# DLRM tower with embedding lookups, pairwise products and a three-layer network

A Trainium2 kernel in raw Bass, and a series of changes to it. Each change is traced through the code, then its result is given.

The batch of 2048 samples is handled as 16 tiles of 128. The 17 small fields are looked up with one-hot matmuls on the tensor engine over tables held in SBUF as three BF16 parts, and the 15 large fields are gathered from DRAM by indirect DMAs that gpsimd issues into `emb`. The vector engine picks the small rows out of PSUM and multiplies pairs of fields into `prod`. The tensor engine sums and transposes most of those products into `Z_BANK`, transposes the sums that the vector engine makes of the rest, and runs the three layers, while the scalar engine builds one-hots, copies embeddings into `E_BANK` and applies most of the activations. The engines work in software-pipelined windows over the tiles, ordered by hand-written semaphore counts such as `made`, `landed`, `looked`, `picked` and `summed`.

## The inputs

The reference program's inputs, by name, type and shape:

~~~text
dense_ctx: float32 [2048, 16]
ids: int32 [2048, 32]
tbl_0: float32 [12500, 16]
tbl_1: float32 [1000, 16]
tbl_2: float32 [1250, 16]
tbl_3: float32 [1000, 16]
tbl_4: float32 [1000, 16]
tbl_5: float32 [12500, 16]
tbl_6: float32 [1250, 16]
tbl_7: float32 [125000, 16]
tbl_8: float32 [125000, 16]
tbl_9: float32 [12500, 16]
tbl_10: float32 [12500, 16]
tbl_11: float32 [1000, 16]
tbl_12: float32 [1250, 16]
tbl_13: float32 [125000, 16]
tbl_14: float32 [1250, 16]
tbl_15: float32 [125000, 16]
tbl_16: float32 [1250, 16]
tbl_17: float32 [125000, 16]
tbl_18: float32 [1000, 16]
tbl_19: float32 [1250, 16]
tbl_20: float32 [1250, 16]
tbl_21: float32 [1250, 16]
tbl_22: float32 [1250, 16]
tbl_23: float32 [1000, 16]
tbl_24: float32 [1000, 16]
tbl_25: float32 [1250, 16]
tbl_26: float32 [12500, 16]
tbl_27: float32 [125000, 16]
tbl_28: float32 [12500, 16]
tbl_29: float32 [125000, 16]
tbl_30: float32 [125000, 16]
tbl_31: float32 [125000, 16]
W_top1: float32 [512, 512]
b_top1: float32 [512]
W_top2: float32 [512, 256]
b_top2: float32 [256]
W_top3: float32 [256, 1]
~~~

## The kernel

This version passes the check below. Parts that the changes do not touch are left out, as marked.

~~~python
from contextlib import ExitStack
import concourse.bass as bass
from concourse import mybir
P = 128
B, F, D = 2048, 32, 16
N_DENSE, H1, H2 = 16, 512, 256
N_PAIRS = F * (F - 1) // 2
TILES = B // P
CHUNKS = (N_PAIRS + N_DENSE) // P
LAST = N_PAIRS - (CHUNKS - 1) * P
F32 = mybir.dt.float32
BF16 = mybir.dt.bfloat16
F16 = mybir.dt.float16
I32 = mybir.dt.int32
U8 = mybir.dt.uint8
ALU = mybir.AluOpType
ACT = mybir.ActivationFunctionType
AX = mybir.AxisListType
VOCABS = [12500, 1000, 1250, 1000, 1000, 12500, 1250, 125000, 125000, 12500, 12500, 1000, 1250, 125000, 1250, 125000,
          1250, 125000, 1000, 1250, 1250, 1250, 1250, 1000, 1000, 1250, 12500, 125000, 12500, 125000, 125000, 125000]
SMALL = [f for f in range(F) if VOCABS[f] == 1250] + [f for f in range(F) if VOCABS[f] == 1000]
LARGE = [f for f in range(F) if f not in SMALL]
FIELDS = SMALL + LARGE
S = len(SMALL)
TENS = sum(VOCABS[f] == 1250 for f in SMALL)
EIGHTS = S - TENS
ROWS = 125
CANDS = [VOCABS[f] // ROWS for f in SMALL]
CAND_AT = [sum(CANDS[:i]) for i in range(S + 1)]
N_CANDS = CAND_AT[S]
SLOTS = max(CANDS)
FAR = -2.0 ** 126
ROUNDS = [(0, 3), (3, 3), (6, 2), (8, 2), (10, 4), (14, 3)]
PARTS = 3
SUB = 16
EVEN = ROWS // 16 * 16
STRETCHES = [(0, 9), (9, 8)]
TURNED = 4
GROUPS = [7, 5, 3]
GROUP_AT = [S + sum(GROUPS[:g]) for g in range(len(GROUPS) + 1)]
RUN = 5
SHIFTS = (S - 1) // 2
CIRCLES = [(GROUPS[0] - 1) // 2, (GROUPS[1] - 1) // 2, 0]
SMALL_PLACE = SHIFTS
PLACES = [SHIFTS + GROUP_AT[g] + sum(CIRCLES[:g + 1]) for g in range(len(GROUPS))]
N_PLACES = SHIFTS + F + sum(CIRCLES)
PAIR_AT = [0, S * SHIFTS]
for g_, n_ in enumerate(GROUPS):
    PAIR_AT.append(PAIR_AT[-1] + n_ * GROUP_AT[g_])
    PAIR_AT.append(PAIR_AT[-1] + n_ * (n_ - 1) // 2)
TURN_SUMS = 3
SUM_AT = TURN_SUMS * P
N_SUMS = N_PAIRS - SUM_AT
LAST_PIECES = [(1, 0, 3), (1, 3, 2), (2, 0, 1), (2, 1, 1), (2, 2, 1)]
def mlp_input_rows():
    rows = []
    def pair(i, j):
        a, b = sorted((FIELDS[i], FIELDS[j]))
        rows.append(a * (2 * F - a - 1) // 2 + b - a - 1)
    for k in range(SHIFTS, 0, -1):
        for i in range(S):
            pair(i, (i - k) % S)
    for a, n, circle in zip(GROUP_AT, GROUPS, CIRCLES):
        for j in range(a, a + n):
            for i in range(a):
# ... lines 66 to 74 left out
    assert sorted(rows) == list(range(N_PAIRS))
    return rows + list(range(N_PAIRS, N_PAIRS + N_DENSE))
def runs_of(fields):
    runs = []
    for pos, f in enumerate(fields):
        if runs and runs[-1][1] + runs[-1][2] == f:
            runs[-1][2] += 1
        else:
            runs.append([pos, f, 1])
    return runs
def dlrm_tower(nc, dense, ids, small_ids, ids_dram, tables, w1, b1, w2, b2, w3, out):
    with ExitStack() as ctx:
        def sb(name, shape, dt=F32):
            return ctx.enter_context(nc.sbuf_tensor(name, shape, dt))
        def sem(name):
            return ctx.enter_context(nc.semaphore(name))
        emb = sb("emb", [P, TILES, N_PLACES * D])
        idx = sb("idx", [P, TILES, F], I32)
        tab = sb("tab", [ROWS, N_CANDS * D])
        parts = sb("parts", [ROWS, PARTS, N_CANDS * D], BF16)
        ids_flat = sb("ids_flat", [P, S, SUB], I32)
        groups_int = sb("groups_int", [P, S, SUB], I32)
        groups_u8 = sb("groups_u8", [P, S, SUB], U8)
        gids = sb("gids", [P, 2, S * P], U8)
        distance = sb("distance", [ROWS, S * P], BF16)
        onehot = sb("onehot", [ROWS, 2, S, P], BF16)
        row_int = sb("row_int", [P, 1], I32)
        row = sb("row", [P, 1])
        minus_row = sb("minus_row", [P, 1])
        row_ten_int = sb("row_ten_int", [P, 1], I32)
        row_ten = sb("row_ten", [P, 1])
        one = sb("one", [P, 1])
        scrap = sb("scrap", [P, 1])
        cand_int = sb("cand_int", [P, SLOTS], I32)
        field_int = sb("field_int", [P, TENS, SLOTS], I32)
        place_int = sb("place_int", [P, TENS * SLOTS], I32)
# ... lines 111 to 114 left out
        far_eight = sb("far_eight", [P, EIGHTS * D * CANDS[TENS]], BF16)
        tenth = sb("tenth", [P, TILES, F], I32)
        of_ten = sb("of_ten", [P, TILES, F])
        of_eight = sb("of_eight", [P, TILES, F], I32)
        mask = sb("mask", [P, TILES, S * SLOTS], BF16)
        named_ten = sb("named_ten", [P, B], BF16)
        named_eight = sb("named_eight", [P, B], BF16)
# ... lines 122 to 134 left out
        bank = ctx.enter_context(nc.psum_tensor("bank", [P, 8, 512], F32))
        Z_BANK, E_BANK, H1_BANK, H2_BANK, LOOK_BANK = 0, 2, 3, 5, 6
        Y_COL = 2 * P
        END_H1_BANK, END_H2_BANK = (3, 4, 6, 7), (5, 0)
        CAND_BANK, CAND_COL = 3, 400
        WAKE_BANK, WAKES = 5, 12
        TURN_BANK = [(6, 7), (3, 4), (5, 3), (4, 5)]
# ... lines 142 to 153 left out
        others_steps = sem("others_steps")
        groups_steps = sem("groups_steps")
        groups_stored = sem("groups_stored")
        gids_loaded = [sem(f"gids_loaded{i}") for i in range(2)]
        cand_steps = sem("cand_steps")
        masks_made = sem("masks_made")
        awake = sem("awake")
        mask_turned = sem("mask_turned")
        named_made = sem("named_made")
        tab_loaded = [sem(f"tab_loaded{i}") for i in range(len(ROUNDS))]
        tab_copied = sem("tab_copied")
        first_rest = sem("first_rest")
        second_part = sem("second_part")
        parts_made = sem("parts_made")
        first_onehot = sem("first_onehot")
        distance_made = sem("distance_made")
        onehot_made = sem("onehot_made")
        looked = sem("looked")
        picked = sem("picked")
        wrapped = sem("wrapped")
        landed = [[sem(f"landed{g}_{i}") for i in range(2)] for g in range(len(GROUPS))]
        last_landed = [sem(f"last_landed{i}") for i in range(len(LAST_PIECES))]
        e_copied = sem("e_copied")
        made = sem("made")
        last_made = sem("last_made")
        summed = sem("summed")
        z_summed = sem("z_summed")
        z_copied = sem("z_copied")
        h1_ready = sem("h1_ready")
        h1_done = sem("h1_done")
        h1_end = sem("h1_end")
        h2_ready = sem("h2_ready")
        h2_done = sem("h2_done")
        h2_end = sem("h2_end")
        y_ready = sem("y_ready")
        y_copied = sem("y_copied")
        stored = sem("stored")
        dense_v = dense.rearrange("(t p) m -> p t m", p=P)
        scratch = ids_dram[0:1, :, :].rearrange("k f b -> (k f b)").bitcast(U8)
        def cols_of(r):
            first, n = ROUNDS[r]
            return slice(CAND_AT[first] * D, CAND_AT[first + n] * D)
        def width_of(r):
            first, n = ROUNDS[r]
            return (CAND_AT[first + n] - CAND_AT[first]) * D
        def emb_at(t, place, n):
            return emb[:, bass.ds(t, 1), place * D:(place + n) * D]
        def strided(a, dims):
            return bass.AP(tensor=a.tensor, offset=a.offset, ap=[a.ap[0]] + dims)
        SMALL_STEP, GROUP0_STEP, CIRCLE0_STEP, GROUP1_STEP, CIRCLE1_STEP, BANK_STEP, LAST_STEP = range(7)
        GROUP_STEPS = [GROUP0_STEP, GROUP1_STEP, BANK_STEP]
        STEPS = 7
        COPIES = 3
        LAST_TILE = TILES - 1
        def steps_done(t, step):
            return STEPS * t + step + 1
        def copies_done(t, copy):
            return COPIES * t + copy + 1
        def chunks_done(t, c):
            return CHUNKS * t + c + 1
        SUMS = 2
        def sums_done(t, k):
            return SUMS * t + k + 1
        def rounds_done(t, r):
            return len(ROUNDS) * t + r + 1
        def stretches_done(t, k):
            return len(STRETCHES) * (t - 1) + k + 1
        block = ctx.enter_context(nc.Block())
        def load_tables(eng, r, skip=0, count=None):
            first, n = ROUNDS[r]
            for i in range(first + skip, first + (count or n)):
                rows = tables[SMALL[i]].rearrange("(p x) d -> p (x d)", x=CANDS[i])
                at = slice(CAND_AT[i] * D, CAND_AT[i + 1] * D)
                eng.dma_start(tab[0:EVEN, at], rows[0:EVEN, :]).then_inc(tab_loaded[r], 16)
                eng.dma_start(tab[EVEN:ROWS, at], rows[EVEN:ROWS, :]).then_inc(tab_loaded[r], 16)
        @block.sync
        def _(sp):
            sp.dma_start(ids_flat[:], small_ids.rearrange("f (p n) -> p f n", n=SUB)).then_inc(flat_loaded, 16)
            load_tables(sp, 0)
            def load_gids(t):
                sp.dma_start(gids[:, t % 2, :], scratch[t * S * P:(t + 1) * S * P].rearrange("(o x) -> o x", o=1)
                             .to_broadcast([P, S * P])).then_inc(gids_loaded[t % 2], 16)
            def load_dense(t):
                sp.dma_start(z_last[:, t % 2, N_SUMS:N_SUMS + N_DENSE], dense_v[:, t, :]
                             ).then_inc(dense_loaded[t % 2], 16)
            sp.wait_ge(groups_steps, 4)
            sp.dma_start(scratch[0:S * B].rearrange("(p x) -> p x", p=P), groups_u8[:].rearrange("p f n -> p (f n)")
                         ).then_inc(groups_stored, 16)
            load_tables(sp, 2)
            load_tables(sp, 4, 0, 2)
            sp.wait_ge(groups_stored, 16)
            load_gids(0)
            load_tables(sp, 4, 2)
            load_tables(sp, 5)
            load_gids(1)
            load_dense(0)
            load_dense(1)
            sp.dma_start(w1_sb[:], w1.rearrange("(c p) n -> p c n", p=P)).then_inc(w_loaded, 16)
            sp.dma_start(w2_sb[:], w2.rearrange("(c p) n -> p c n", p=P)).then_inc(w_loaded, 16)
            sp.dma_start(w3_sb[:], w3).then_inc(w_loaded, 16)
            sp.dma_start(b1_sb[:], b1).then_inc(w_loaded, 16)
            sp.dma_start(b2_sb[:], b2).then_inc(w_loaded, 16)
            sp.wait_ge(first_onehot, 1)
            load_gids(2)
            for t in range(2, TILES):
                if t + 1 < TILES:
                    sp.wait_ge(distance_made, stretches_done(t - 1, len(STRETCHES) - 1))
                    load_gids(t + 1)
                sp.wait_ge(summed, chunks_done(t - 2, CHUNKS - 1))
                load_dense(t)
            out_row = out.rearrange("b o -> o b")
            sp.wait_ge(y_copied, TILES)
            sp.dma_start(out_row[:, 0:LAST_TILE * P], y[:, 0:LAST_TILE * P]).then_inc(stored, 16)
            sp.wait_ge(y_copied, TILES + 1)
            sp.dma_start(out_row[:, LAST_TILE * P:B], y[:, LAST_TILE * P:B]).then_inc(stored, 16)
            sp.wait_ge(stored, 32)
        @block.gpsimd
        def _(pool):
            nc.gpsimd.iota(row_int[:], pattern=[[1, 1]], base=0, channel_multiplier=1).then_inc(iotas_made, 1)
            nc.gpsimd.iota(cand_int[:], pattern=[[1, SLOTS]], base=0, channel_multiplier=0).then_inc(iotas_made, 1)
            nc.gpsimd.iota(field_int[:], pattern=[[1, TENS], [0, SLOTS]], base=0, channel_multiplier=0
                           ).then_inc(iotas_made, 1)
            nc.gpsimd.iota(place_int[:], pattern=[[1, TENS * SLOTS]], base=0, channel_multiplier=0
                           ).then_inc(iotas_made, 1)
            nc.gpsimd.memset(ident[:], 0.0).then_inc(ident_zeroed, 1)
            pool.wait_ge(ident_zeroed, 1)
            nc.gpsimd.affine_select(out=ident[:], in_=ident[:], compare_op=ALU.not_equal, fill=1.0, base=0,
                                    pattern=[[-1, P]], channel_multiplier=1).then_inc(ident_ready, 1)
            pool.wait_ge(first_ids_loaded, 16)
            for t in range(TILES):
                if t == 1:
                    pool.wait_ge(ids_loaded, 16)
                for g, n in enumerate(GROUPS):
                    if t >= 2:
                        pool.wait_ge(made, steps_done(t - 2, GROUP_STEPS[g]))
                    for i in range(n):
                        f = FIELDS[GROUP_AT[g] + i]
                        at = (PLACES[g] + i) * D
                        done = landed[g][t % 2]
                        if t == LAST_TILE:
                            for k, (group, first, count) in enumerate(LAST_PIECES):
                                if group == g and first <= i < first + count:
                                    done = last_landed[k]
                        nc.gpsimd.indirect_dma_start(
                            emb[:, t, at:at + D], None, tables[f],
                            bass.IndirectOffsetOnAxis(ap=idx[:, t, f:f + 1], axis=0)
                        ).then_inc(done, 16)
                        place = GROUP_AT[g] + i - S
                        if t < LAST_TILE and place % RUN == RUN - 1:
                            pool.wait_ge(done, 16 * (t // 2 * n + i + 1))
        @block.vector
        def _(dve):
            nc.vector.memset(one[:], 1.0).then_inc(ones_made, 1)
            nc.vector.memset(y[:, 0:1], 0.0).then_inc(y_copied, 1)
            nc.vector.memset(y[:, 1:2], 0.0).then_inc(h1_done, 2)
            dve.wait_ge(iotas_made, 4)
            nc.vector.tensor_copy(row[:], row_int[:]).then_inc(row_steps, 1)
            nc.vector.tensor_scalar(minus_row[:], row_int[:], -1.0, None, ALU.mult).then_inc(consts_made, 1)
            nc.vector.tensor_copy(bank[:, CAND_BANK, CAND_COL:CAND_COL + SLOTS], cand_int[:]).then_inc(consts_made, 1)
            nc.vector.tensor_scalar(row_ten_int[:], row_int[:], 6554, None, ALU.mult).then_inc(row_steps, 1)
            dve.wait_ge(row_steps, 2)
            nc.vector.tensor_scalar(row_ten_int[:], row_ten_int[:], 16, None, ALU.logical_shift_right
                                    ).then_inc(row_steps, 1)
            dve.wait_ge(row_steps, 3)
# ... lines 318 to 328 left out
                                      strided(others[:], [[SLOTS, fields], [0, D], [1, n]])).then_inc(others_steps, 1)
            dve.wait_ge(ident_ready, 1)
            nc.vector.tensor_copy(ident_bf[:], ident[:]).then_inc(ident_bf_ready, 1)
            dve.wait_ge(flat_loaded, 16)
            nc.vector.tensor_scalar(groups_int[:, 0:TENS, :], ids_flat[:, 0:TENS, :], 6554, None, ALU.mult
                                    ).then_inc(groups_steps, 1)
            nc.vector.tensor_scalar(groups_int[:, TENS:S, :], ids_flat[:, TENS:S, :], 3, None,
                                    ALU.logical_shift_right).then_inc(groups_steps, 1)
            dve.wait_ge(groups_steps, 2)
            nc.vector.tensor_scalar(groups_int[:, 0:TENS, :], groups_int[:, 0:TENS, :], 16, None,
                                    ALU.logical_shift_right).then_inc(groups_steps, 1)
            dve.wait_ge(groups_steps, 3)
            nc.vector.tensor_copy(groups_u8[:], groups_int[:]).then_inc(groups_steps, 1)
            def candidates(first, end, steps):
                tiles = slice(first, end)
                nc.vector.tensor_scalar(tenth[:, tiles, :], idx[:, tiles, :], 6554, None, ALU.mult
                                        ).then_inc(cand_steps, 1)
                nc.vector.tensor_scalar(of_eight[:, tiles, :], idx[:, tiles, :], 7, None, ALU.bitwise_and)
                dve.wait_ge(cand_steps, steps + 1)
                nc.vector.tensor_scalar(tenth[:, tiles, :], tenth[:, tiles, :], 16, None, ALU.logical_shift_right
                                        ).then_inc(cand_steps, 1)
                dve.wait_ge(cand_steps, steps + 2)
                nc.vector.scalar_tensor_tensor(out=of_ten[:, tiles, :], in0=tenth[:, tiles, :], scalar=-10.0,
                                               in1=idx[:, tiles, :], op0=ALU.mult, op1=ALU.add
                                               ).then_inc(cand_steps, 1)
                dve.wait_ge(cand_steps, steps + 3)
                for at0, fields, cand in ((0, SMALL[0:TENS], of_ten), (TENS, SMALL[TENS:S], of_eight)):
                    for pos, f, count in runs_of(fields):
                        at = (at0 + pos) * SLOTS
                        c = cand[:, tiles, f:f + count]
                        number = bank[:, CAND_BANK, CAND_COL:CAND_COL + SLOTS]
                        nc.vector.tensor_tensor(
                            mask[:, tiles, at:at + count * SLOTS].rearrange("p t (f c) -> p t f c", c=SLOTS),
                            strided(c, [c.ap[1], c.ap[2], [0, SLOTS]]),
                            strided(number, [[0, end - first], [0, count], [1, SLOTS]]), ALU.is_equal
                        ).then_inc(masks_made, 1)
            dve.wait_ge(first_ids_loaded, 16)
# ... lines 366 to 368 left out
            def rest_after_first(r):
                dve.wait_ge(tab_copied, 2 * r + 2)
                left = bank[0:ROWS, r, 0:width_of(r)]
                nc.vector.tensor_tensor(left, left, parts[:, 0, cols_of(r)], ALU.subtract).then_inc(first_rest, 1)
            def third_part(r):
                dve.wait_ge(second_part, r + 1)
                nc.vector.tensor_tensor(parts[:, 2, cols_of(r)], bank[0:ROWS, r, 0:width_of(r)],
                                        parts[:, 1, cols_of(r)], ALU.subtract).then_inc(parts_made, 1)
            def onehot_of_first():
                dve.wait_ge(gids_loaded[0], 16)
                nc.vector.tensor_scalar(onehot[:, 0, :, :].rearrange("p f (j n) -> p f j n", n=SUB),
                                        gids[0:ROWS, 0, :].rearrange("p (j f n) -> p f j n", f=S, n=SUB),
                                        row[0:ROWS, :], None, ALU.is_equal).then_inc(first_onehot, 1)
            def pick(t, r, look_bank=None):
                dve.wait_ge(looked, rounds_done(t, r))
                first, n = ROUNDS[r]
                from_bank = LOOK_BANK + r % 2 if look_bank is None else look_bank
                nc.vector.tensor_reduce(
                    emb_at(t, SMALL_PLACE + first, n).rearrange("p a x -> p (a x)"),
                    bank[:, from_bank, 0:width_of(r)].rearrange("p (x c) -> p x c", c=CANDS[first]),
                    AX.X, ALU.max).then_inc(picked, 1)
            def small_products(t, after=True):
                dve.wait_ge(e_copied, copies_done(t, 0))
                dve.wait_ge(wrapped, t + 1)
                if after:
                    dve.wait_ge(summed, chunks_done(t - 1, 1))
                nc.vector.tensor_tensor(
                    prod[:, 0:PAIR_AT[1] * D].rearrange("p (k x) -> p k x", k=SHIFTS),
                    strided(bank[:, E_BANK, 0:S * D], [[0, SHIFTS], [1, S * D]]),
                    strided(emb_at(t, 0, SHIFTS + S), [[D, SHIFTS], [1, S * D]]), ALU.mult).then_inc(made, 1)
            def group_with_before(t, g, first, n):
                a = GROUP_AT[g]
                at = PAIR_AT[1 + 2 * g] + first * a
                return nc.vector.tensor_tensor(
                    prod[:, at * D:(at + n * a) * D].rearrange("p (j i d) -> p j i d", j=n, d=D),
                    strided(emb_at(t, PLACES[g] + first, n), [[D, n], [0, a], [1, D]]),
                    strided(bank[:, E_BANK, 0:a * D], [[0, n], [D, a], [1, D]]), ALU.mult)
            def circle(t, g):
                a, n, k = GROUP_AT[g], GROUPS[g], CIRCLES[g]
                at = PAIR_AT[2 + 2 * g]
                return nc.vector.tensor_tensor(
                    prod[:, at * D:(at + k * n) * D].rearrange("p (k x) -> p k x", k=k),
                    strided(bank[:, E_BANK, a * D:(a + n) * D], [[0, k], [1, n * D]]),
                    strided(emb_at(t, PLACES[g] - k, k + n), [[D, k], [1, n * D]]), ALU.mult)
            def last_group_inside(t):
                g = len(GROUPS) - 1
                at = PAIR_AT[2 + 2 * g]
                for k in range(1, GROUPS[g]):
                    n = GROUPS[g] - k
                    last = nc.vector.tensor_tensor(
                        prod[:, at * D:(at + n) * D],
                        strided(emb_at(t, PLACES[g], n), [[1, n * D]]),
                        strided(emb_at(t, PLACES[g] + k, n), [[1, n * D]]), ALU.mult)
                    at += n
                return last
            def sum_pairs(t, place, first, end):
                nc.vector.tensor_reduce(z_last[:, place, first - SUM_AT:end - SUM_AT],
                                        prod[:, first * D:end * D].rearrange("p (a d) -> p a d", d=D),
                                        AX.X, ALU.add).then_inc(z_summed, 1)
            def window(t, place, lands, before=1, look=True, last=False):
                small_products(t, before > 0)
                if before == 0:
                    candidates(TURNED, TILES, 3)
                if look:
                    pick(t + 1, 0)
                    pick(t + 1, 1)
                dve.wait_ge(landed[0][place], lands * 16 * GROUPS[0])
                group_with_before(t, 0, 0, GROUPS[0]).then_inc(made, 1)
                if look:
                    pick(t + 1, 2)
                    pick(t + 1, 3)
                dve.wait_ge(e_copied, copies_done(t, 1))
                if before > 0:
                    dve.wait_ge(summed, chunks_done(t - 1, TURN_SUMS - 1))
                    dve.wait_ge(z_summed, sums_done(t - 1, 1))
                circle(t, 0).then_inc(made, 1)
                if last:
                    return
                dve.wait_ge(landed[1][place], lands * 16 * GROUPS[1])
                group_with_before(t, 1, 0, GROUPS[1]).then_inc(made, 1)
                if look:
                    pick(t + 1, 4)
                    pick(t + 1, 5)
                dve.wait_ge(e_copied, copies_done(t, 2))
                circle(t, 1).then_inc(made, 1)
                dve.wait_ge(made, steps_done(t, CIRCLE1_STEP))
                if before > 1:
                    dve.wait_ge(summed, chunks_done(t - 2, CHUNKS - 1))
                sum_pairs(t, place, SUM_AT, PAIR_AT[5])
                dve.wait_ge(landed[2][place], lands * 16 * GROUPS[2])
                group_with_before(t, 2, 0, GROUPS[2]).then_inc(made, 1)
                last_group_inside(t).then_inc(made, 1)
                dve.wait_ge(made, steps_done(t, LAST_STEP))
                sum_pairs(t, place, PAIR_AT[5], N_PAIRS)
            def last_fields(t, place):
                def piece(k):
                    g, first, n = LAST_PIECES[k]
                    dve.wait_ge(last_landed[k], 16 * n)
                    return group_with_before(t, g, first, n)
                row2 = GROUP_AT[2]
                dve.wait_ge(summed, chunks_done(t - 2, CHUNKS - 1))
                piece(0)
                piece(1).then_inc(made, 1)
                dve.wait_ge(e_copied, copies_done(t, 2))
                circle(t, 1)
                piece(2).then_inc(last_made, 1)
                dve.wait_ge(last_made, 1)
                sum_pairs(t, place, SUM_AT, PAIR_AT[5] + row2)
                piece(3)
                piece(4)
                last_group_inside(t).then_inc(last_made, 1)
                dve.wait_ge(last_made, 2)
                sum_pairs(t, place, PAIR_AT[5] + row2, N_PAIRS)
            rest_after_first(0)
            for r in range(len(ROUNDS)):
                if r + 1 < len(ROUNDS):
                    rest_after_first(r + 1)
                third_part(r)
                if r == 2:
                    onehot_of_first()
                if r > 2:
                    pick(0, r - 3, look_bank=r - 3)
            for r in range(len(ROUNDS) - 3, len(ROUNDS)):
                pick(0, r, look_bank=r)
            window(0, 0, 1, before=0)
            window(1, 1, 1, before=1)
            with dve.Fori(0, (TILES - 4) // 2) as j:
                window(2 * j + 2, 0, j + 2, before=2)
                window(2 * j + 3, 1, j + 2, before=2)
            window(TILES - 2, 0, TILES // 2, before=2)
            window(LAST_TILE, 1, TILES // 2, before=2, look=False, last=True)
            last_fields(LAST_TILE, 1)
            t = LAST_TILE
            dve.wait_ge(w_loaded, 80)
            for k, n in enumerate((1, 3)):
                dve.wait_ge(h1_ready, 4 * t + n + 1)
                nc.vector.tensor_scalar(h1T[:, n, :], bank[:, END_H1_BANK[n], 0:P], b1_sb[:, n:n + 1], 0.0,
                                        ALU.add, ALU.max).then_inc(h1_end, 1)
            dve.wait_ge(h2_ready, t + 2)
            nc.vector.tensor_scalar(h2T[:, 1, :], bank[:, END_H2_BANK[1], 0:P], b2_sb[:, 1:2], 0.0,
                                    ALU.add, ALU.max).then_inc(h2_end, 1)
        @block.tensor
        def _(pe):
            n_masks = len(runs_of(SMALL[0:TENS])) + len(runs_of(SMALL[TENS:S]))
            def wake():
                for k in range(WAKES):
                    mm = nc.tensor.matmul(bank[:, WAKE_BANK, :], ident_bf[:], far_ten[:, 0:512], start=True, stop=True)
                mm.then_inc(awake, 1)
            def turn_masks(k):
                for b, rows, first in ((TURN_BANK[k][0], TENS * SLOTS, 0),
                                       (TURN_BANK[k][1], EIGHTS * SLOTS, TENS * SLOTS)):
                    for i in range(TURNED):
                        mm = nc.tensor.matmul(bank[0:rows, b, i * P:(i + 1) * P],
                                              mask[:, k * TURNED + i, first:first + rows], ident_bf[:],
                                              start=True, stop=True)
                    mm.then_inc(mask_turned, 1)
            def look_up(t, place, r, look_bank=None):
                first, n = ROUNDS[r]
                to_bank = LOOK_BANK + r % 2 if look_bank is None else look_bank
# ... lines 528 to 539 left out
            def look_up_rounds(t, place, rounds):
                for r in rounds:
                    if r == 0:
                        pe.wait_ge(onehot_made, stretches_done(t, len(STRETCHES) - 1))
                    pe.wait_ge(picked, rounds_done(t, r) - 2)
                    look_up(t, place, r)
            def sum_chunk(t, place, c, step):
                pe.wait_ge(made, steps_done(t, step))
                v = prod[:, c * P * D:(c + 1) * P * D].rearrange("p (a d) -> p d a", d=D)
                for d in range(D):
                    mm = nc.tensor.matmul(bank[:, Z_BANK + place, c * P:(c + 1) * P], v[:, d, :], ident[:],
                                          start=(d == 0), stop=(d == D - 1), is_transpose=True)
                mm.then_inc(summed, 1)
            def turn(place, c):
                at = (c - TURN_SUMS) * P
                nc.tensor.matmul(bank[:, Z_BANK + place, c * P:(c + 1) * P], z_last[:, place, at:at + P], ident[:],
                                 start=True, stop=True, is_transpose=True).then_inc(summed, 1)
            def turn_sums(t, place, loads):
                pe.wait_ge(z_summed, sums_done(t, SUMS - 1))
                pe.wait_ge(dense_loaded[place], loads * 16)
                turn(place, 3)
            def layer1(t, place, n):
                if n == 0:
                    pe.wait_ge(z_copied, t + 1)
                pe.wait_ge(h1_done, 4 * t + n + 1)
                for c in range(CHUNKS):
                    mm = nc.tensor.matmul(bank[:, H1_BANK + n % 2, 0:P], w1_sb[:, c, n * P:(n + 1) * P],
                                          zT[:, place, c, :], start=(c == 0), stop=(c == CHUNKS - 1))
                mm.then_inc(h1_ready, 1)
            def layer2(t):
                pe.wait_ge(y_copied, t + 1)
                pe.wait_ge(h1_done, 4 * t + 4 + 2)
                for m in range(H2 // P):
                    for c in range(H1 // P):
                        mm = nc.tensor.matmul(bank[:, H2_BANK, m * P:(m + 1) * P], w2_sb[:, c, m * P:(m + 1) * P],
                                              h1T[:, c, :], start=(c == 0), stop=(c == H1 // P - 1))
                mm.then_inc(h2_ready, 1)
            def layer3(t):
                pe.wait_ge(h2_done, 2 * t + 2)
                for c in range(H2 // P):
                    mm = nc.tensor.matmul(bank[0:1, H2_BANK, Y_COL:Y_COL + P], w3_sb[:, c:c + 1],
                                          h2T[:, c, :], start=(c == 0), stop=(c == H2 // P - 1))
                mm.then_inc(y_ready, 1)
            def window(t, place, loads, before=2, look=True, ahead=True):
                if before > 0:
                    sum_chunk(t - 1, 1 - place, 2, GROUP1_STEP)
                    turn_sums(t - 1, 1 - place, loads)
                if before > 1:
                    layer2(t - 2)
                if before > 0:
                    layer1(t - 1, 1 - place, 0)
                if before > 1:
                    layer3(t - 2)
                if look:
                    look_up_rounds(t + 1, 1 - place, (2, 3))
                sum_chunk(t, place, 0, SMALL_STEP)
                if before > 0:
                    layer1(t - 1, 1 - place, 1)
                else:
                    pe.wait_ge(masks_made, 2 * n_masks)
                    turn_masks(1)
                if look:
                    look_up_rounds(t + 1, 1 - place, (4, 5))
                if before == 0:
                    pe.wait_ge(named_made, 3)
                    turn_masks(2)
                sum_chunk(t, place, 1, CIRCLE0_STEP)
                if before > 0:
                    layer1(t - 1, 1 - place, 2)
                else:
                    pe.wait_ge(named_made, 6)
                    turn_masks(3)
                if ahead:
                    look_up_rounds(t + 2, place, (0,))
                if before > 0:
                    layer1(t - 1, 1 - place, 3)
                if ahead:
                    look_up_rounds(t + 2, place, (1,))
# ... lines 618 to 648 left out
            layer2(t - 1)
            pe.wait_ge(picked, rounds_done(t, len(ROUNDS) - 1))
            def add_chunks(chunks):
                for c in chunks:
                    for n in range(H1 // P):
                        mm = nc.tensor.matmul(bank[:, END_H1_BANK[n], 0:P], w1_sb[:, c, n * P:(n + 1) * P],
                                              zT[:, 1, c, :], start=(c == 0), stop=(c == CHUNKS - 1))
                        if c == CHUNKS - 1:
                            mm.then_inc(h1_ready, 1)
# ... lines 658 to 663 left out
            pe.wait_ge(z_summed, sums_done(t, 1))
            pe.wait_ge(dense_loaded[1], TILES // 2 * 16)
            turn(1, 3)
            pe.wait_ge(z_copied, t + 3)
# ... lines 668 to 687 left out
        def _(act):
            def second_part_of(r):
                act.wait_ge(first_rest, r + 1)
                nc.scalar.copy(parts[:, 1, cols_of(r)], bank[0:ROWS, r, 0:width_of(r)]).then_inc(second_part, 1)
            def first_part_of(r):
                act.wait_ge(tab_loaded[r], 2 * 16 * ROUNDS[r][1])
                c = CANDS[ROUNDS[r][0]]
                nc.scalar.copy(bank[0:ROWS, r, 0:width_of(r)].rearrange("p (f d c) -> p f d c", d=D, c=c),
                               tab[:, cols_of(r)].rearrange("p (f c d) -> p f d c", d=D, c=c)
                               ).then_inc(tab_copied, 1)
                act.wait_ge(tab_copied, 2 * r + 1)
                nc.scalar.copy(parts[:, 0, cols_of(r)], bank[0:ROWS, r, 0:width_of(r)]).then_inc(tab_copied, 1)
            def copy_named(k):
                for i, (named, rows) in enumerate(((named_ten, TENS * SLOTS), (named_eight, EIGHTS * SLOTS))):
                    act.wait_ge(mask_turned, 2 * k + i + 1)
                    nc.scalar.copy(named[0:rows, k * TURNED * P:(k + 1) * TURNED * P],
                                   bank[0:rows, TURN_BANK[k][i], :]).then_inc(named_made, 1)
            def distances(t, place, k, loads, after=True):
                first, n = STRETCHES[k]
                if k == 0:
                    act.wait_ge(gids_loaded[place], 16 * loads)
                    if after:
                        act.wait_ge(onehot_made, stretches_done(t - 1, len(STRETCHES) - 1))
                nc.scalar.activation(
                    distance[:, first * P:(first + n) * P].rearrange("p (f j n) -> p f j n", f=n, n=SUB),
                    gids[0:ROWS, place, :].rearrange("p (j f n) -> p f j n", f=S, n=SUB)[:, first:first + n, :, :],
                    ACT.Abs, bias=minus_row[0:ROWS, :]).then_inc(distance_made, 1)
            def onehots(t, place, k, after_look=True):
                first, n = STRETCHES[k]
                act.wait_ge(distance_made, stretches_done(t, k))
                if after_look and k == 0:
                    act.wait_ge(looked, rounds_done(t - 2, len(ROUNDS) - 1))
                nc.scalar.activation(onehot[:, place, first:first + n, :].rearrange("p f b -> p (f b)"),
                                     distance[:, first * P:(first + n) * P],
                                     ACT.Relu, bias=one[0:ROWS, :], scale=-1.0).then_inc(onehot_made, 1)
            def wrap(t):
                act.wait_ge(picked, rounds_done(t, len(ROUNDS) - 1))
                nc.scalar.copy(emb_at(t, 0, SHIFTS).rearrange("p a x -> p (a x)"),
                               emb_at(t, SMALL_PLACE + S - SHIFTS, SHIFTS).rearrange("p a x -> p (a x)")
                               ).then_inc(wrapped, 1)
            def copy_small(t, after=True):
                if after:
                    act.wait_ge(made, steps_done(t - 1, BANK_STEP))
                nc.scalar.copy(bank[:, E_BANK, 0:S * D], emb_at(t, SMALL_PLACE, S).rearrange("p a x -> p (a x)")
                               ).then_inc(e_copied, 1)
            def copy_group(t, g, read_step):
                act.wait_ge(made, steps_done(t, read_step))
                a, n, k = GROUP_AT[g], GROUPS[g], CIRCLES[g]
                nc.scalar.copy(bank[:, E_BANK, a * D:(a + n) * D],
                               emb_at(t, PLACES[g], n).rearrange("p a x -> p (a x)"))
                nc.scalar.copy(emb_at(t, PLACES[g] - k, k).rearrange("p a x -> p (a x)"),
                               emb_at(t, PLACES[g] + n - k, k).rearrange("p a x -> p (a x)")).then_inc(e_copied, 1)
            def copy_z(t, place):
                act.wait_ge(summed, chunks_done(t, CHUNKS - 1))
                nc.scalar.copy(zT[:, place, :, :],
                               bank[:, Z_BANK + place, :].rearrange("p (c b) -> p c b", c=CHUNKS)
                               ).then_inc(z_copied, 1)
            def relu1(t, n):
                act.wait_ge(h1_ready, 4 * t + n + 1)
                nc.scalar.activation(h1T[:, n, :], bank[:, H1_BANK + n % 2, 0:P], ACT.Relu,
                                     bias=b1_sb[:, n:n + 1]).then_inc(h1_done, 1)
            def relu2(t, m):
                act.wait_ge(h2_ready, t + 1)
                nc.scalar.activation(h2T[:, m, :], bank[:, H2_BANK, m * P:(m + 1) * P], ACT.Relu,
                                     bias=b2_sb[:, m:m + 1]).then_inc(h2_done, 1)
            def copy_y(t):
                act.wait_ge(y_ready, t + 1)
                act.nop(nofuse=True)
                nc.scalar.copy(y[0:1, bass.ts(t, P)], bank[0:1, H2_BANK, Y_COL:Y_COL + P]).then_inc(y_copied, 1)
            def window(t, place, loads, before=2, look=True, ahead=True):
                if ahead:
                    distances(t + 2, place, 0, loads)
                    distances(t + 2, place, 1, loads)
                if before > 0:
                    copy_z(t - 1, 1 - place)
                if before > 1:
                    relu2(t - 2, 0)
                    relu2(t - 2, 1)
                if before > 0:
                    relu1(t - 1, 0)
                if ahead:
                    onehots(t + 2, place, 0)
                copy_group(t, 0, GROUP0_STEP)
                if before == 0:
                    copy_named(1)
                if ahead:
                    onehots(t + 2, place, 1)
                if before > 0:
                    relu1(t - 1, 1)
                else:
                    copy_named(2)
                copy_group(t, 1, GROUP1_STEP)
                if before == 0:
                    copy_named(3)
                if look:
                    wrap(t + 1)
                if before > 0:
                    relu1(t - 1, 2)
                    relu1(t - 1, 3)
                if before > 1:
                    copy_y(t - 2)
                if look:
                    copy_small(t + 1)
            act.dma_start(idx[:, 0, :], ids[:, 0, :]).then_inc(first_ids_loaded, 16)
            act.dma_start(idx[:, 1:TILES, :], ids[:, 1:TILES, :]).then_inc(ids_loaded, 16)
            act.wait_ge(ones_made, 1)
            nc.scalar.activation(scrap[:], one[:], ACT.Relu)
# ... lines 795 to 829 left out
            def copy_end(c, n):
                act.wait_ge(summed, chunks_done(t, c + n - 1))
                nc.scalar.copy(zT[:, 1, c:c + n, :],
                               bank[:, Z_BANK + 1, c * P:(c + n) * P].rearrange("p (c b) -> p c b", c=n)
                               ).then_inc(z_copied, 1)
# ... lines 835 to 849 left out
def kernel(**inputs):
# ... lines 851 to 855 left out
    def given(name, a):
        a = np.ascontiguousarray(a)
        arrays[name] = a
        return nc.dram_tensor(name, a.shape, mybir.dt.from_np(a.dtype), kind="ExternalInput").ap()
# ... lines 860 to 868 left out
    args["ids_dram"] = nc.dram_tensor("small_ids_f16", (2, len(SMALL), B), F16, kind="Internal").ap()
    out = nc.dram_tensor("y_out", (B, 1), F32, kind="ExternalOutput").ap()
# ... lines 871 to 874 left out
~~~

## The check

Each version is built for the chip and then run in the instruction-level simulator with its race detector on. The run must end, and the outputs must be finite and agree with the reference within bounds. A version can fail by a data race (a PSUM bank conflict among them), a semaphore race, a deadlock, NaN or inf, wrong values, a read of memory that it has not written, or a refusal by the build. The simulator fills memory that was never written with NaN and refuses most reads of bytes that still belong to an earlier tile.

## Change 1, to the kernel above

~~~diff
--- before.py
+++ after.py
@@ -12,7 +12,6 @@
 BF16 = mybir.dt.bfloat16
 F16 = mybir.dt.float16
 I32 = mybir.dt.int32
-U8 = mybir.dt.uint8
 ALU = mybir.AluOpType
 ACT = mybir.ActivationFunctionType
 AX = mybir.AxisListType
@@ -22,6 +21,7 @@
 LARGE = [f for f in range(F) if f not in SMALL]
 FIELDS = SMALL + LARGE
 S = len(SMALL)
+L = len(LARGE)
 TENS = sum(VOCABS[f] == 1250 for f in SMALL)
 EIGHTS = S - TENS
 ROWS = 125
@@ -94,8 +94,8 @@
         parts = sb("parts", [ROWS, PARTS, N_CANDS * D], BF16)
         ids_flat = sb("ids_flat", [P, S, SUB], I32)
         groups_int = sb("groups_int", [P, S, SUB], I32)
-        groups_u8 = sb("groups_u8", [P, S, SUB], U8)
-        gids = sb("gids", [P, 2, S * P], U8)
+        groups_f16 = sb("groups_f16", [P, S, SUB], F16)
+        gids = sb("gids", [P, 2, S * P], F16)
         distance = sb("distance", [ROWS, S * P], BF16)
         onehot = sb("onehot", [ROWS, 2, S, P], BF16)
         row_int = sb("row_int", [P, 1], I32)
@@ -189,7 +189,7 @@
         y_copied = sem("y_copied")
         stored = sem("stored")
         dense_v = dense.rearrange("(t p) m -> p t m", p=P)
-        scratch = ids_dram[0:1, :, :].rearrange("k f b -> (k f b)").bitcast(U8)
+        scratch = ids_dram[0:1, :, :].rearrange("k f b -> (k f b)")
         def cols_of(r):
             first, n = ROUNDS[r]
             return slice(CAND_AT[first] * D, CAND_AT[first + n] * D)
@@ -237,7 +237,7 @@
                 sp.dma_start(z_last[:, t % 2, N_SUMS:N_SUMS + N_DENSE], dense_v[:, t, :]
                              ).then_inc(dense_loaded[t % 2], 16)
             sp.wait_ge(groups_steps, 4)
-            sp.dma_start(scratch[0:S * B].rearrange("(p x) -> p x", p=P), groups_u8[:].rearrange("p f n -> p (f n)")
+            sp.dma_start(scratch.rearrange("(p x) -> p x", p=P), groups_f16[:].rearrange("p f n -> p (f n)")
                          ).then_inc(groups_stored, 16)
             load_tables(sp, 2)
             load_tables(sp, 4, 0, 2)
@@ -338,7 +338,7 @@
             nc.vector.tensor_scalar(groups_int[:, 0:TENS, :], groups_int[:, 0:TENS, :], 16, None,
                                     ALU.logical_shift_right).then_inc(groups_steps, 1)
             dve.wait_ge(groups_steps, 3)
-            nc.vector.tensor_copy(groups_u8[:], groups_int[:]).then_inc(groups_steps, 1)
+            nc.vector.tensor_copy(groups_f16[:], groups_int[:]).then_inc(groups_steps, 1)
             def candidates(first, end, steps):
                 tiles = slice(first, end)
                 nc.vector.tensor_scalar(tenth[:, tiles, :], idx[:, tiles, :], 6554, None, ALU.mult
~~~

The change keeps the group numbers as F16 instead of U8, in groups_f16, gids and an uncast scratch, and adds the constant L. Two things are to be checked: whether the store into scratch and the slices in load_gids count the same F16 elements and stay inside ids_dram, and whether every group number is exact in F16 for the comparisons in onehot_of_first and distances.

`ids_dram` is declared `(2, len(SMALL), B)` in `F16`, so `scratch`, its first plane flattened, has 17 * 2048 = 34,816 elements. `groups_f16` has 17 * 16 = 272 elements on each of 128 partitions, again 34,816. `load_gids(t)` takes 2,176 elements from t * 2,176, and tile 15 ends at 34,816. Both DMAs have F16 on both sides, so sync's queue casts nothing; the Trainium skill (DMA: Bandwidth & Descriptors) reserves casts for GpSimd. The store waits for `groups_steps` 4, reached by the copy into `groups_f16`, and `sp.wait_ge(groups_stored, 16)` precedes `load_gids(0)`. Counts, bounds and order hold.

A TENS id reaches 1249: 1249 * 6554 = 8,185,946, below 2^24, and shifting by 16 gives 124. An EIGHTS id reaches 999, and 999 >> 3 is 124. F16 holds every integer up to 2048 exactly. `onehot_of_first` therefore compares exact integers with `row`, and `distances` forms `ACT.Abs` of group minus row, a whole number of at most 124, which BF16 also holds exactly. The one-hots keep their values.

Verdict: it passes the check.

Result: the version passed the check.

## Change 2, on top of change 1

~~~diff
--- before.py
+++ after.py
@@ -38,7 +38,7 @@
 TURNED = 4
 GROUPS = [7, 5, 3]
 GROUP_AT = [S + sum(GROUPS[:g]) for g in range(len(GROUPS) + 1)]
-RUN = 5
+AHEAD = 3
 SHIFTS = (S - 1) // 2
 CIRCLES = [(GROUPS[0] - 1) // 2, (GROUPS[1] - 1) // 2, 0]
 SMALL_PLACE = SHIFTS
@@ -171,8 +171,7 @@
         looked = sem("looked")
         picked = sem("picked")
         wrapped = sem("wrapped")
-        landed = [[sem(f"landed{g}_{i}") for i in range(2)] for g in range(len(GROUPS))]
-        last_landed = [sem(f"last_landed{i}") for i in range(len(LAST_PIECES))]
+        landed = [sem(f"landed{i}") for i in range(AHEAD)]
         e_copied = sem("e_copied")
         made = sem("made")
         last_made = sem("last_made")
@@ -284,23 +283,16 @@
                 if t == 1:
                     pool.wait_ge(ids_loaded, 16)
                 for g, n in enumerate(GROUPS):
-                    if t >= 2:
-                        pool.wait_ge(made, steps_done(t - 2, GROUP_STEPS[g]))
                     for i in range(n):
+                        gather = t * L + GROUP_AT[g] - S + i
+                        if gather >= AHEAD:
+                            pool.wait_ge(landed[gather % AHEAD], 16 * (gather // AHEAD))
                         f = FIELDS[GROUP_AT[g] + i]
                         at = (PLACES[g] + i) * D
-                        done = landed[g][t % 2]
-                        if t == LAST_TILE:
-                            for k, (group, first, count) in enumerate(LAST_PIECES):
-                                if group == g and first <= i < first + count:
-                                    done = last_landed[k]
                         nc.gpsimd.indirect_dma_start(
                             emb[:, t, at:at + D], None, tables[f],
                             bass.IndirectOffsetOnAxis(ap=idx[:, t, f:f + 1], axis=0)
-                        ).then_inc(done, 16)
-                        place = GROUP_AT[g] + i - S
-                        if t < LAST_TILE and place % RUN == RUN - 1:
-                            pool.wait_ge(done, 16 * (t // 2 * n + i + 1))
+                        ).then_inc(landed[gather % AHEAD], 16)
         @block.vector
         def _(dve):
             nc.vector.memset(one[:], 1.0).then_inc(ones_made, 1)
@@ -425,6 +417,10 @@
                 nc.vector.tensor_reduce(z_last[:, place, first - SUM_AT:end - SUM_AT],
                                         prod[:, first * D:end * D].rearrange("p (a d) -> p a d", d=D),
                                         AX.X, ALU.add).then_inc(z_summed, 1)
+            def wait_for_fields(place, lands, end):
+                for gather in range(place * L + end - S - AHEAD, place * L + end - S):
+                    dve.wait_ge(landed[gather % AHEAD],
+                                (lands - 1) * (2 * L // AHEAD * 16) + 16 * (gather // AHEAD + 1))
             def window(t, place, lands, before=1, look=True, last=False):
                 small_products(t, before > 0)
                 if before == 0:
@@ -432,7 +428,7 @@
                 if look:
                     pick(t + 1, 0)
                     pick(t + 1, 1)
-                dve.wait_ge(landed[0][place], lands * 16 * GROUPS[0])
+                wait_for_fields(place, lands, GROUP_AT[1])
                 group_with_before(t, 0, 0, GROUPS[0]).then_inc(made, 1)
                 if look:
                     pick(t + 1, 2)
@@ -444,7 +440,7 @@
                 circle(t, 0).then_inc(made, 1)
                 if last:
                     return
-                dve.wait_ge(landed[1][place], lands * 16 * GROUPS[1])
+                wait_for_fields(place, lands, GROUP_AT[2])
                 group_with_before(t, 1, 0, GROUPS[1]).then_inc(made, 1)
                 if look:
                     pick(t + 1, 4)
@@ -455,7 +451,7 @@
                 if before > 1:
                     dve.wait_ge(summed, chunks_done(t - 2, CHUNKS - 1))
                 sum_pairs(t, place, SUM_AT, PAIR_AT[5])
-                dve.wait_ge(landed[2][place], lands * 16 * GROUPS[2])
+                wait_for_fields(place, lands, GROUP_AT[3])
                 group_with_before(t, 2, 0, GROUPS[2]).then_inc(made, 1)
                 last_group_inside(t).then_inc(made, 1)
                 dve.wait_ge(made, steps_done(t, LAST_STEP))
@@ -463,7 +459,7 @@
             def last_fields(t, place):
                 def piece(k):
                     g, first, n = LAST_PIECES[k]
-                    dve.wait_ge(last_landed[k], 16 * n)
+                    wait_for_fields(place, TILES // 2, GROUP_AT[g] + first + n)
                     return group_with_before(t, g, first, n)
                 row2 = GROUP_AT[2]
                 dve.wait_ge(summed, chunks_done(t - 2, CHUNKS - 1))
~~~

The change rotates the gathers over AHEAD = 3 landed semaphores, with one wait before each reuse, and drops gpsimd's waits on made. Two things are to be checked: whether the counts in wait_for_fields are reached only once every field up to end has landed, inside the Fori loop too, and whether no gather writes a part of emb that another engine still has to read.

Gather t * 15 + place increments `landed[gather % AHEAD]`, and before it gpsimd waits there for `16 * (gather // AHEAD)`, the sum of all earlier gathers on that semaphore. One gather per semaphore is in flight, so 16 * m means that m have landed. Two tiles make 30 gathers, ten per semaphore, and `2 * L // AHEAD * 16` is 160; 30 % 3 = 0 keeps the rotation. For `GROUP_AT[1]` in tile 0, dve waits on gathers 4, 5 and 6: 32, 32 and 48, together seven gathers. In the `Fori`, `lands` is j + 2 for tiles 2j + 2 and 2j + 3, which is t // 2 + 1. The counts are exact there too.

`emb` has a separate slice for each of the 16 tiles, and a gather writes `emb[:, t, at:at + D]` once, at places 28 to 34 or 37 to 44. `wrap`, `pick` and `copy_group` write places 0 to 7, 8 to 24, and 25 to 27 with 35 to 36. No gather meets another tile's data or these places, so the dropped waits on `made` guarded no overwrite.

Verdict: it passes the check.

Result: the version passed the check.

## Change 3, on top of change 2

~~~diff
--- before.py
+++ after.py
@@ -38,7 +38,7 @@
 TURNED = 4
 GROUPS = [7, 5, 3]
 GROUP_AT = [S + sum(GROUPS[:g]) for g in range(len(GROUPS) + 1)]
-AHEAD = 3
+AHEAD = 2
 SHIFTS = (S - 1) // 2
 CIRCLES = [(GROUPS[0] - 1) // 2, (GROUPS[1] - 1) // 2, 0]
 SMALL_PLACE = SHIFTS
@@ -200,7 +200,6 @@
         def strided(a, dims):
             return bass.AP(tensor=a.tensor, offset=a.offset, ap=[a.ap[0]] + dims)
         SMALL_STEP, GROUP0_STEP, CIRCLE0_STEP, GROUP1_STEP, CIRCLE1_STEP, BANK_STEP, LAST_STEP = range(7)
-        GROUP_STEPS = [GROUP0_STEP, GROUP1_STEP, BANK_STEP]
         STEPS = 7
         COPIES = 3
         LAST_TILE = TILES - 1
~~~

The change lowers AHEAD from 3 to 2, so the gathers alternate between two landed semaphores, and deletes the list GROUP_STEPS. Two things are to be checked: whether two tiles' 2 * L gathers divide evenly over the semaphores, so that the counts in wait_for_fields hold for both places, and whether waiting for the last two gathers before end shows that all earlier ones have landed.

With `AHEAD = 2` the two-tile cycle of 30 gathers puts 15 on each semaphore, and `2 * L // AHEAD * 16` is 240. One tile has an odd 15 gathers, so tile 1 begins on `landed[1]`; `wait_for_fields` numbers its gathers from `place * L`, which is 15 there, so parity and count follow. Since 30 is even, each later cycle repeats the same parity with 240 more. The counts hold for both places.

Before issuing any gather after the first two, gpsimd waits on its semaphore for `16 * (gather // AHEAD)`, so the gather two earlier has landed in full and each semaphore has one in flight. The two gathers before `end` are neighbours, one even and one odd. For `GROUP_AT[1]` in tile 0 they are 5 and 6: dve waits for 48 on `landed[1]`, covering 1, 3 and 5, and for 64 on `landed[0]`, covering 0, 2, 4 and 6. All seven fields have landed when both waits pass. `GROUP_STEPS` served gpsimd's wait on `made`, which the version it starts from no longer contains.

Verdict: it passes the check.

Result: the version passed the check.

## Change 4, on top of change 1

~~~diff
--- before.py
+++ after.py
@@ -38,7 +38,7 @@
 TURNED = 4
 GROUPS = [7, 5, 3]
 GROUP_AT = [S + sum(GROUPS[:g]) for g in range(len(GROUPS) + 1)]
-RUN = 5
+AHEAD = 2
 SHIFTS = (S - 1) // 2
 CIRCLES = [(GROUPS[0] - 1) // 2, (GROUPS[1] - 1) // 2, 0]
 SMALL_PLACE = SHIFTS
@@ -201,7 +201,6 @@
         def strided(a, dims):
             return bass.AP(tensor=a.tensor, offset=a.offset, ap=[a.ap[0]] + dims)
         SMALL_STEP, GROUP0_STEP, CIRCLE0_STEP, GROUP1_STEP, CIRCLE1_STEP, BANK_STEP, LAST_STEP = range(7)
-        GROUP_STEPS = [GROUP0_STEP, GROUP1_STEP, BANK_STEP]
         STEPS = 7
         COPIES = 3
         LAST_TILE = TILES - 1
@@ -279,28 +278,31 @@
             pool.wait_ge(ident_zeroed, 1)
             nc.gpsimd.affine_select(out=ident[:], in_=ident[:], compare_op=ALU.not_equal, fill=1.0, base=0,
                                     pattern=[[-1, P]], channel_multiplier=1).then_inc(ident_ready, 1)
+            def landing(t, place):
+                g = max(k for k in range(len(GROUPS)) if GROUP_AT[k] <= S + place)
+                i = S + place - GROUP_AT[g]
+                if t == LAST_TILE:
+                    for k, (group, first, count) in enumerate(LAST_PIECES):
+                        if group == g and first <= i < first + count:
+                            return last_landed[k], i - first + 1
+                return landed[g][t % 2], t // 2 * GROUPS[g] + i + 1
+            def wait_for_landing(gather):
+                signal, count = landing(gather // L, gather % L)
+                pool.wait_ge(signal, 16 * count)
             pool.wait_ge(first_ids_loaded, 16)
             for t in range(TILES):
                 if t == 1:
                     pool.wait_ge(ids_loaded, 16)
-                for g, n in enumerate(GROUPS):
-                    if t >= 2:
-                        pool.wait_ge(made, steps_done(t - 2, GROUP_STEPS[g]))
-                    for i in range(n):
-                        f = FIELDS[GROUP_AT[g] + i]
-                        at = (PLACES[g] + i) * D
-                        done = landed[g][t % 2]
-                        if t == LAST_TILE:
-                            for k, (group, first, count) in enumerate(LAST_PIECES):
-                                if group == g and first <= i < first + count:
-                                    done = last_landed[k]
-                        nc.gpsimd.indirect_dma_start(
-                            emb[:, t, at:at + D], None, tables[f],
-                            bass.IndirectOffsetOnAxis(ap=idx[:, t, f:f + 1], axis=0)
-                        ).then_inc(done, 16)
-                        place = GROUP_AT[g] + i - S
-                        if t < LAST_TILE and place % RUN == RUN - 1:
-                            pool.wait_ge(done, 16 * (t // 2 * n + i + 1))
+                for place in range(L):
+                    if t * L + place >= AHEAD:
+                        wait_for_landing(t * L + place - AHEAD)
+                    f = FIELDS[S + place]
+                    g = max(k for k in range(len(GROUPS)) if GROUP_AT[k] <= S + place)
+                    at = (PLACES[g] + S + place - GROUP_AT[g]) * D
+                    nc.gpsimd.indirect_dma_start(
+                        emb[:, t, at:at + D], None, tables[f],
+                        bass.IndirectOffsetOnAxis(ap=idx[:, t, f:f + 1], axis=0)
+                    ).then_inc(landing(t, place)[0], 16)
         @block.vector
         def _(dve):
             nc.vector.memset(one[:], 1.0).then_inc(ones_made, 1)
~~~

The change makes gpsimd wait, before each gather, for the gather AHEAD = 2 places earlier on its existing landed or last_landed semaphore, and drops its waits on made. Two things are to be checked: whether no gather writes a part of emb still to be read, and whether the count in wait_for_landing can be reached only by gathers up to the one it names.

`emb` has its own slice for each of the 16 tiles, and each gather writes `emb[:, t, at:at + D]` once, at places 28 to 34 or 37 to 44. No later tile's gather returns to those bytes, so dropping the waits on `made` exposes nothing that is still to be read.

In tile 0, places 0 and 1 are issued without a wait, and `landing` gives both `landed[0][0]`. Before place 2, `wait_for_landing(0)` asks that semaphore for 16 * 1 = 16 while both gathers may be in flight, each adding 16. By the Trainium skill (DMA: Bandwidth & Descriptors), 16 engines post +1 independently, and two DMAs sharing a semaphore can fill each other's count. Eight increments from each gather already make 16, so the wait can pass with gather 0 unfinished; it does not identify the gather it names. That is a semaphore race on `landed[0][0]`.

On a chip only the pacing would loosen: dve waits for whole groups or, in the last tile, whole pieces, 112 on `landed[0][0]` for tile 0, and place 8's wait for that total precedes tile 2's gathers.

Verdict: it fails with a semaphore race.

Result: the version failed with a semaphore race.

~~~text
SemaphoreRace: Pool (I-170) waits for semaphore $139 landed0_0 >= 16, which can be met by Pool (I-164) (incremented it to 16) and also by Pool (I-167) (incremented it to 32): on hardware the wait may pass after either.
~~~
